# Reuse of the hidden-activation buffers in the expert phase: Vector self-ordering and the `hl_ready` count

A Trainium2 kernel in raw Bass, reviewed for correctness before it was run.

## The reference

~~~python
import numpy as np
import jax
import jax.numpy as jnp
def _softmax(x, axis=-1):
    return jax.nn.softmax(x, axis=axis)
def _gelu(x):
    return jax.nn.gelu(x, approximate=True)
def _silu(x):
    return jax.nn.silu(x)
def _sigmoid(x):
    return jax.nn.sigmoid(x)
def _layernorm(x, axis=-1, eps=1e-05):
    m = jnp.mean(x, axis=axis, keepdims=True)
    v = jnp.var(x, axis=axis, keepdims=True)
    return (x - m) / jnp.sqrt(v + eps)
def _scatter_add(tgt, idx, src, axis=0):
    return tgt.at[idx].add(src)
def _segment_sum(src, seg, n):
    return jax.ops.segment_sum(src, seg, n)
kernel_name = 'mk_recurrent_d1_jaxref_r8_b737e2'
def setup_inputs(seed: int=0):
    np.random.seed(seed)
    _w = jnp.asarray
    def _L0_attn_setup():
        import jax, jax.numpy as jnp
        import numpy as np
        import math
        EMB = 256
        HEADS = 16
        HEAD_DIM = EMB // HEADS
        SCALE = math.sqrt(HEAD_DIM)
        def srms_norm(x, eps_min=1e-12):
            d = x.shape[-1]
            xf = x.astype(jnp.float32)
            norm = jnp.linalg.norm(xf * (1.0 / math.sqrt(d)), axis=-1, keepdims=True)
            norm = jnp.maximum(norm, eps_min)
            return (xf / norm).astype(x.dtype)
        key = jax.random.key(seed)
        ks = jax.random.split(key, 6)
        x = jax.random.normal(ks[0], (4, 512, EMB), dtype=jnp.float32)
        std = 1.0 / math.sqrt(EMB)
        Wq = jax.random.normal(ks[1], (EMB, EMB), dtype=jnp.float32) * std
        Wk = jax.random.normal(ks[2], (EMB, EMB), dtype=jnp.float32) * std
        Wv = jax.random.normal(ks[3], (EMB, EMB), dtype=jnp.float32) * std
        Wu = jax.random.normal(ks[4], (EMB, EMB), dtype=jnp.float32) * std
        Wo = jax.random.normal(ks[5], (EMB, EMB), dtype=jnp.float32) * std
        return {'x': x, 'Wq': Wq, 'Wk': Wk, 'Wv': Wv, 'Wu': Wu, 'Wo': Wo}
    _L0_attn_in = _L0_attn_setup()
    def _L0_ffn_setup():
        import jax, jax.numpy as jnp
        import numpy as np
        TOP_K = 4
        def _silu_and_mul(gu):
            g, u = jnp.split(gu, 2, axis=-1)
            return jax.nn.silu(g) * u
        key = jax.random.key(seed)
        ks = jax.random.split(key, 7)
        H, E, I, Is = (256, 16, 176, 704)
        s = 0.02
        return {'hidden_states': jax.random.normal(ks[0], (4, 128, H), dtype=jnp.float32), 'gate_w': jax.random.normal(ks[1], (E, H), dtype=jnp.float32) * s, 'sgate_w': jax.random.normal(ks[2], (1, H), dtype=jnp.float32) * s, 'w13': jax.random.normal(ks[3], (E, 2 * I, H), dtype=jnp.float32) * s, 'w2': jax.random.normal(ks[4], (E, H, I), dtype=jnp.float32) * s, 'shared_gate_up_w': jax.random.normal(ks[5], (2 * Is, H), dtype=jnp.float32) * s, 'shared_down_w': jax.random.normal(ks[6], (H, Is), dtype=jnp.float32) * s}
    _L0_ffn_in = _L0_ffn_setup()
    _d = {'L0_attn_x': _L0_attn_in['x'], 'L0_attn_Wq': _L0_attn_in['Wq'], 'L0_attn_Wk': _L0_attn_in['Wk'], 'L0_attn_Wv': _L0_attn_in['Wv'], 'L0_attn_Wu': _L0_attn_in['Wu'], 'L0_attn_Wo': _L0_attn_in['Wo'], 'L0_ffn_gate_w': _L0_ffn_in['gate_w'], 'L0_ffn_sgate_w': _L0_ffn_in['sgate_w'], 'L0_ffn_w13': _L0_ffn_in['w13'], 'L0_ffn_w2': _L0_ffn_in['w2'], 'L0_ffn_shared_gate_up_w': _L0_ffn_in['shared_gate_up_w'], 'L0_ffn_shared_down_w': _L0_ffn_in['shared_down_w']}
    _x0 = _d['L0_attn_x']
    _d['L0_attn_x'] = jax.random.normal(jax.random.fold_in(jax.random.key(seed), 1), (4, 1024, 256), dtype=_x0.dtype)
    del _x0
    return _d
def reference(L0_attn_x, L0_attn_Wq, L0_attn_Wk, L0_attn_Wv, L0_attn_Wu, L0_attn_Wo, L0_ffn_gate_w, L0_ffn_sgate_w, L0_ffn_w13, L0_ffn_w2, L0_ffn_shared_gate_up_w, L0_ffn_shared_down_w):
    def _L0_attn_ref(x, Wq, Wk, Wv, Wu, Wo):
        import jax, jax.numpy as jnp
        import numpy as np
        import math
        EMB = 256
        HEADS = 16
        HEAD_DIM = EMB // HEADS
        SCALE = math.sqrt(HEAD_DIM)
        def srms_norm(x, eps_min=1e-12):
            d = x.shape[-1]
            xf = x.astype(jnp.float32)
            norm = jnp.linalg.norm(xf * (1.0 / math.sqrt(d)), axis=-1, keepdims=True)
            norm = jnp.maximum(norm, eps_min)
            return (xf / norm).astype(x.dtype)
        B, L, D = x.shape
        H, dh = (HEADS, HEAD_DIM)
        q = (x @ Wq).reshape(B, L, H, dh).transpose(0, 2, 1, 3)
        k = (x @ Wk).reshape(B, L, H, dh).transpose(0, 2, 1, 3)
        v = (x @ Wv).reshape(B, L, H, dh).transpose(0, 2, 1, 3)
        u = (x @ Wu).reshape(B, L, H, dh).transpose(0, 2, 1, 3)
        q = jax.nn.relu(q) / SCALE
        k = jax.nn.relu(k) / SCALE
        u = jax.nn.silu(u)
        kv = jnp.einsum('bhlk,bhlv->bhkv', k, v)
        out = jnp.einsum('bhlk,bhkv->bhlv', q, kv)
        out = srms_norm(out) * u
        out = out.transpose(0, 2, 1, 3).reshape(B, L, D)
        return out @ Wo
    def _L0_ffn_ref(hidden_states, gate_w, sgate_w, w13, w2, shared_gate_up_w, shared_down_w):
        import jax, jax.numpy as jnp
        import numpy as np
        TOP_K = 4
        def _silu_and_mul(gu):
            g, u = jnp.split(gu, 2, axis=-1)
            return jax.nn.silu(g) * u
        B, S, H = hidden_states.shape
        x = hidden_states.reshape(-1, H)
        E = gate_w.shape[0]
        shared = _silu_and_mul(x @ shared_gate_up_w.T) @ shared_down_w.T
        shared = shared * jax.nn.sigmoid(x @ sgate_w.T)
        router_logits = x @ gate_w.T
        routing_weights = jax.nn.softmax(router_logits.astype(jnp.float32), axis=-1)
        topk_w, topk_ids = jax.lax.top_k(routing_weights, TOP_K)
        def body(acc, ew):
            w13_e, w2_e, e = ew
            coef = jnp.sum(jnp.where(topk_ids == e, topk_w, 0.0), axis=-1)
            h = _silu_and_mul(x @ w13_e.T)
            acc = acc + (h @ w2_e.T).astype(jnp.float32) * coef[:, None]
            return (acc, None)
        init = jnp.zeros((x.shape[0], H), dtype=jnp.float32)
        sparse_out, _ = jax.lax.scan(body, init, (w13, w2, jnp.arange(E)))
        out = shared + sparse_out.astype(x.dtype)
        return out.reshape(B, S, H)
    x = L0_attn_x
    xn = _layernorm(x, axis=-1)
    s = _L0_attn_ref(xn, L0_attn_Wq, L0_attn_Wk, L0_attn_Wv, L0_attn_Wu, L0_attn_Wo)
    g = _silu(_L0_ffn_ref(xn, L0_ffn_gate_w, L0_ffn_sgate_w, L0_ffn_w13, L0_ffn_w2, L0_ffn_shared_gate_up_w, L0_ffn_shared_down_w))
    x = x + s * g
    return x
_drawn_inputs = setup_inputs
def setup_inputs(seed=0):
    import zlib
    import numpy as np
    out = dict(_drawn_inputs(seed))
    spreads = {}
    factors = {'L0_attn_Wq': 8.0,
     'L0_attn_Wk': 8.0,
     'L0_attn_Wv': 8.0,
     'L0_attn_Wu': 8.0,
     'L0_attn_Wo': 8.0,
     'L0_ffn_gate_w': 8.0,
     'L0_ffn_sgate_w': 8.0,
     'L0_ffn_w13': 8.0,
     'L0_ffn_w2': 8.0,
     'L0_ffn_shared_gate_up_w': 8.0,
     'L0_ffn_shared_down_w': 8.0}
    for name, (base, spread) in spreads.items():
        noise = np.random.default_rng([zlib.crc32(name.encode()), seed]).standard_normal(out[name].shape)
        drawn = base * np.exp(spread * noise) if base else spread * noise
        out[name] = jnp.asarray(drawn.astype(out[name].dtype))
    for name, factor in factors.items():
        out[name] = (out[name] * factor).astype(out[name].dtype)
    return out
~~~

## The kernel before

This version failed with a data race:

~~~text
RaceCondition: Single-core race (core 0)
WRITE(h0) without proper synchronization with prior op READ(h0) which is DVE instruction #827, but this WRITE is only synchronized with DVE instructions through #826.
Prior Instruction I-1694 : DVE TensorTensor wait:S[e_hh_ready]>=R[DVE_tmp_1691] out=[dt.float32r@h0_lo_set:[[256, 128], [1, 256]]] in=[dt.float32@h0_set:[[256, 128], [1, 256]], dt.float32@h0_hi_set:[[256, 128], [1, 256]]] op=AluOpType.subtract 
Current Instruction I-1713 : DVE TensorTensor wait:S[e_sg_ready]>=R[DVE_tmp_1710] out=[dt.float32@h0_set:[[256, 128], [1, 256]]] in=[dt.float32@psU_set:[[512, 128], [1, 256]], dt.float32@sg0_set:[[256, 128], [1, 256]]] op=AluOpType.mult 
~~~

~~~python
from contextlib import ExitStack
import concourse.bass as bass
from concourse import mybir
ALU = mybir.AluOpType
ACT = mybir.ActivationFunctionType
AX = mybir.AxisListType
F32 = mybir.dt.float32
R32 = mybir.dt.float32r
I32 = mybir.dt.int32
P = 128
H = 256
KC = H // P
T = 256
S = T // P
HEAD = 16
E = 16
I = 176
SHARED = 4
NE = E + SHARED
IR = I - P
EPS = 1e-5
NONE = -3.0e38
MAGIC = float(0x5F3759DF)
CK, CV, CU, CG, CQ = 0, 256, 512, 768, 786
NG = CQ - CG
NPROJ = CQ + 256
NUP = 3 * P
CD = KC * NUP
NW = CD + 2 * H
def build(nc, x, wproj, wo, wffn, consts, out):
    NT = out.shape[0] // P
    NU = NT // S
    NB = 4
    UB = NU // NB
    TB = UB * S
    with ExitStack() as top:
        def psum(name, ctx):
            return ctx.enter_context(nc.psum_tensor(name, [P, 512], F32))
        def sem(name, ctx):
            return ctx.enter_context(nc.semaphore(name))
        def sb(name, shape, dt, ctx):
            return ctx.enter_context(nc.sbuf_tensor(name, shape, dt))
        xT_hi = sb("xT_hi", [P, KC, NU * T], R32, top)
        xT_lo = sb("xT_lo", [P, KC, NU * T], R32, top)
        s_sb = sb("s_sb", [P, NT, H], F32, top)
        coef = sb("coef", [P, NT, NE], F32, top)
        x_v = x.rearrange("(n s p) h -> n p s h", s=S, p=P)
        out_v = out.rearrange("(n s p) h -> n p s h", s=S, p=P)
        attention(nc, top, sb, psum, sem, x_v, wproj, wo, consts, xT_hi, xT_lo, s_sb, coef, NT, NB, UB, TB)
        with ExitStack() as mid:
            acc = sb("acc", [P, NT, H], F32, mid)
            experts(nc, sb, psum, sem, wffn, xT_hi, xT_lo, coef, acc, NU)
            finish(nc, sb, sem, x_v, s_sb, acc, out_v, NU)
def rsqrt_steps(nc, link, v, vh, i32, y, t):
    link(nc.vector.tensor_scalar(i32, v.bitcast(I32), 1, None, ALU.logical_shift_right))
    nc.vector.tensor_scalar(vh, v, -0.5, None, ALU.mult)
    link(nc.vector.tensor_scalar(y.bitcast(I32), i32, -1.0, MAGIC, ALU.mult, ALU.add))
    for _ in range(4):
        link(nc.vector.tensor_tensor(t, vh, y, ALU.mult))
        link(nc.vector.tensor_tensor(t, t, y, ALU.mult))
        link(nc.vector.scalar_tensor_tensor(out=y, in0=t, scalar=1.5, in1=y, op0=ALU.add, op1=ALU.mult))
RSQRT_LINKS = 14
def attention(nc, top, sb, psum, sem, x_v, wproj, wo, consts, xT_hi, xT_lo, s_sb, coef, NT, NB, UB, TB):
    with ExitStack() as ctx:
        ident = sb("ident", [P, P], F32, ctx)
        mask = sb("mask", [P, P], F32, ctx)
        wp_raw = sb("wp_raw", [P, KC * NPROJ], F32, ctx)
        wp_hi = sb("wp_hi", [P, KC, NPROJ], R32, ctx)
        wp_lo = sb("wp_lo", [P, KC, NPROJ], R32, ctx)
        wo_raw = sb("wo_raw", [P, KC * H], F32, ctx)
        wo_hi = sb("wo_hi", [P, KC, H], R32, ctx)
        wo_lo = sb("wo_lo", [P, KC, H], R32, ctx)
        xin = sb("xin", [P, 2, S, H], F32, ctx)
        xn = sb("xn", [P, 2, S, H], F32, ctx)
        xs_hi = sb("xs_hi", [P, 2, KC, T], R32, ctx)
        xs_lo = sb("xs_lo", [P, 2, KC, T], R32, ctx)
        stats = sb("stats", [P, S, 6], F32, ctx)
        mv = sb("mv", [P, S, 2], F32, ctx)
        var = sb("var", [P, S], F32, ctx)
        varh = sb("varh", [P, S], F32, ctx)
        vari = sb("vari", [P, S], I32, ctx)
        rstd = sb("rstd", [P, S], F32, ctx)
        vart = sb("vart", [P, S], F32, ctx)
        k_hi = sb("k_hi", [P, S, H], R32, ctx)
        k_lo = sb("k_lo", [P, S, H], R32, ctx)
        v_hi = sb("v_hi", [P, S, H], R32, ctx)
        v_lo = sb("v_lo", [P, S, H], R32, ctx)
        q_hi = sb("q_hi", [P, KC, UB * T], R32, ctx)
        q_lo = sb("q_lo", [P, KC, UB * T], R32, ctx)
        kvm = sb("kvm", [P, KC, P], F32, ctx)
        kv_hi = sb("kv_hi", [P, KC, P], R32, ctx)
        kv_lo = sb("kv_lo", [P, KC, P], R32, ctx)
        u_sb = sb("u_sb", [P, TB, H], F32, ctx)
        sq = sb("sq", [P, 2, H], F32, ctx)
        ms = sb("ms", [P, TB * HEAD], F32, ctx)
        msh = sb("msh", [P, TB * HEAD], F32, ctx)
        msi = sb("msi", [P, TB * HEAD], I32, ctx)
        mst = sb("mst", [P, TB * HEAD], F32, ctx)
        rn = sb("rn", [P, TB * HEAD], F32, ctx)
        at = sb("at", [P, 2, H], F32, ctx)
        aT_hi = sb("aT_hi", [P, 2, KC, P], R32, ctx)
        aT_lo = sb("aT_lo", [P, 2, KC, P], R32, ctx)
        lg = sb("lg", [P, TB, 25], F32, ctx)
        top8 = sb("top8", [P, TB, 8], F32, ctx)
        rp = sb("rp", [P, TB, 24], F32, ctx)
        lga = sb("lga", [P, NT, 17], F32, ctx)
        rpa = sb("rpa", [P, NT, E], F32, ctx)
        lmax = sb("lmax", [P, NT], F32, ctx)
        ex = sb("ex", [P, NT, E], F32, ctx)
        den = sb("den", [P, NT], F32, ctx)
        gt = sb("gt", [P, NT], F32, ctx)
        psX = psum("psX", ctx)
        psKV = [psum(f"psKV{i}", ctx) for i in range(2)]
        psUG = [psum(f"psUG{i}", ctx) for i in range(2)]
        psQ = psum("psQ", ctx)
        psA = [psum(f"psA{i}", ctx) for i in range(2)]
        psT = [psX, psQ]
        s_w = sem("a_w", ctx)
        w_hi_done = sem("a_w_hi", ctx)
        w_done = sem("a_w_done", ctx)
        x_in = [sem(f"a_x_in{i}", ctx) for i in range(2)]
        x_copied = [sem(f"a_x_copied{i}", ctx) for i in range(2)]
        xn_ready = sem("a_xn_ready", ctx)
        xT_ps = sem("a_xT_ps", ctx)
        xh_ready = sem("a_xh_ready", ctx)
        xs_ready = sem("a_xs_ready", ctx)
        kv_ps = sem("a_kv_ps", ctx)
        kvh_ready = sem("a_kvh_ready", ctx)
        kvl_ready = sem("a_kvl_ready", ctx)
        ug_ps = sem("a_ug_ps", ctx)
        u_ready = sem("a_u_ready", ctx)
        q_ps = sem("a_q_ps", ctx)
        qh_ready = sem("a_qh_ready", ctx)
        unit_out = sem("a_unit_out", ctx)
        kva_ps = sem("a_kva_ps", ctx)
        kvb_ready = sem("a_kvb_ready", ctx)
        o_ps = sem("a_o_ps", ctx)
        sq_ready = sem("a_sq_ready", ctx)
        p_done = sem("a_p_done", ctx)
        at_ready = sem("a_at_ready", ctx)
        aT_ps = sem("a_aT_ps", ctx)
        ah_ready = sem("a_ah_ready", ctx)
        as_ready = sem("a_as_ready", ctx)
        s_ps = sem("a_s_ps", ctx)
        s_done = sem("a_s_done", ctx)
        d_ready = sem("a_d_ready", ctx)
        ex_ready = sem("a_ex_ready", ctx)
        dve_own = sem("a_dve_own", ctx)
        dve_passed = sem("a_dve_passed", ctx)
        def f32(ap):
            return ap.bitcast(F32)
        with nc.Block() as block:
            @block.sync
            def _(sp):
                for p in range(2):
                    sp.sem_inc(x_copied[p], 16)
                sp.dma_start(ident[:, :], consts[:, 0:P]).then_inc(s_w, 16)
                sp.dma_start(xin[:, 0], x_v[0]).then_inc(x_in[0], 16)
                sp.dma_start(wp_raw[:, :], wproj).then_inc(s_w, 16)
                sp.dma_start(xin[:, 1], x_v[1]).then_inc(x_in[1], 16)
                sp.dma_start(mask[:, :], consts[:, P:2 * P]).then_inc(s_w, 16)
                sp.dma_start(wo_raw[:, :], wo).then_inc(s_w, 16)
                with sp.Fori(0, NB) as b:
                    for u in range(UB):
                        n, p = b * UB + u, u % 2
                        sp.wait_ge(xs_ready, n + 1)
                        sp.dma_start(f32(xT_hi[:, :, bass.ds(n * T, T)]), f32(xs_hi[:, p])).then_inc(x_copied[p], 16)
                        sp.dma_start(f32(xT_lo[:, :, bass.ds(n * T, T)]), f32(xs_lo[:, p])).then_inc(x_copied[p], 16)
                        sp.wait_ge(xn_ready, n + 1)
                        sp.dma_start(xin[:, p], x_v[bass.ds(n + 2, 1)].rearrange("o p s h -> p (o s) h")).then_inc(x_in[p], 16)
                for p in range(2):
                    sp.wait_ge(x_copied[p], 32 * (NB * UB // 2) + 16)
                    sp.wait_ge(x_in[p], 16 * (NB * UB // 2 + 1))
            @block.scalar
            def _(act):
                nc.scalar.sem_inc(s_done, 1)
                act.wait_ge(s_w, 64)
                nc.scalar.copy(wp_hi[:, :, :].rearrange("p k n -> p (k n)"), wp_raw[:, :])
                nc.scalar.copy(wo_hi[:, :, :].rearrange("p k n -> p (k n)"), wo_raw[:, :]).then_inc(w_hi_done, 1)
                act.wait_ge(xT_ps, 1)
                nc.scalar.copy(xs_hi[:, 0].rearrange("p k t -> p (k t)"), psX[:, :]).then_inc(xh_ready, 1)
                with act.Fori(0, NB) as b:
                    for u in range(UB):
                        n, p = b * UB + u, u % 2
                        for s in range(S):
                            act.wait_ge(kv_ps, n * S + s + 1)
                            nc.scalar.activation(k_hi[:, s], psKV[s][:, 0:H], ACT.Relu)
                            nc.scalar.copy(v_hi[:, s], psKV[s][:, H:2 * H]).then_inc(kvh_ready, 1)
                        act.wait_ge(xT_ps, n + 2)
                        act.wait_ge(x_copied[1 - p], b * (32 * UB // 2) + 32 * ((u + 1) // 2) + 16)
                        nc.scalar.copy(xs_hi[:, 1 - p].rearrange("p k t -> p (k t)"), psX[:, :]).then_inc(xh_ready, 1)
                        for s in range(S):
                            act.wait_ge(ug_ps, n * S + s + 1)
                            nc.scalar.activation(u_sb[:, u * S + s, :], psUG[s][:, 0:H], ACT.Silu).then_inc(u_ready, 1)
                        act.wait_ge(q_ps, n + 1)
                        nc.scalar.activation(q_hi[:, :, u * T:(u + 1) * T],
                                             psQ[:, :].rearrange("p (k t) -> p k t", k=KC), ACT.Relu).then_inc(qh_ready, 1)
                    for t in range(TB):
                        act.wait_ge(o_ps, b * TB + t + 1)
                        nc.scalar.activation(sq[:, t % 2], psKV[t % 2][:, 0:H], ACT.Square).then_inc(sq_ready, 1)
                    def head_out(t):
                        act.wait_ge(s_ps, b * TB + t + 1)
                        nc.scalar.copy(s_sb[:, bass.ds(b * TB + t, 1), :].rearrange("p o h -> p (o h)"),
                                       psUG[t % 2][:, 0:H]).then_inc(s_done, 1)
                    for t in range(TB):
                        act.wait_ge(aT_ps, b * TB + t + 1)
                        nc.scalar.copy(aT_hi[:, t % 2].rearrange("p k t -> p (k t)"), psT[t % 2][:, 0:H]).then_inc(ah_ready, 1)
                        if t:
                            head_out(t - 1)
                    head_out(TB - 1)
                act.wait_ge(d_ready, 1)
                nc.scalar.activation(ex[:, :, :], ex[:, :, :], ACT.Exp)
                nc.scalar.activation(gt[:, :], lga[:, :, 0], ACT.Tanh, scale=0.5).then_inc(ex_ready, 1)
            @block.vector
            def _(dve):
                count = [0, 0]
                def link(ins):
                    ins.then_inc(dve_own, 1)
                    count[1] += 1
                    dve.wait_ge(dve_own, count[0] + count[1])
                def normalise(m_in, p):
                    dve.wait_ge(x_in[p], m_in)
                    for s in range(S):
                        last = nc.vector.bn_stats(stats[:, s, :], xin[:, p, s, :])
                    link(last)
                    dve.sem_inc(dve_passed, 1)
                    for s in range(S):
                        last = nc.vector.bn_aggr(mv[:, s, :], stats[:, s, :])
                    link(last)
                    link(nc.vector.tensor_scalar(var[:, :], mv[:, :, 1], EPS, None, ALU.add))
                    rsqrt_steps(nc, link, var[:, :], varh[:, :], vari[:, :], rstd[:, :], vart[:, :])
                    for s in range(S):
                        last = nc.vector.tensor_scalar(xn[:, p, s, :], xin[:, p, s, :], mv[:, s, 0:1],
                                                       rstd[:, s:s + 1], ALU.subtract, ALU.mult)
                    last.then_inc(xn_ready, 1)
                def split_x(p):
                    nc.vector.tensor_tensor(xs_lo[:, p].rearrange("p k t -> p (k t)"), psX[:, :],
                                            f32(xs_hi[:, p].rearrange("p k t -> p (k t)")), ALU.subtract).then_inc(xs_ready, 1)
                nc.vector.sem_inc(unit_out, 1)
                nc.vector.memset(lg[:, :, :], NONE)
                normalise(16, 0)
                dve.wait_ge(w_hi_done, 1)
                nc.vector.tensor_tensor(wp_lo[:, :, :].rearrange("p k n -> p (k n)"), wp_raw[:, :],
                                        f32(wp_hi[:, :, :].rearrange("p k n -> p (k n)")), ALU.subtract)
                nc.vector.tensor_tensor(wo_lo[:, :, :].rearrange("p k n -> p (k n)"), wo_raw[:, :],
                                        f32(wo_hi[:, :, :].rearrange("p k n -> p (k n)")), ALU.subtract).then_inc(w_done, 1)
                dve.wait_ge(xh_ready, 1)
                split_x(0)
                normalise(16, 1)
                LINKS0 = count[1]
                links_per_seq = UB * (3 + RSQRT_LINKS) + 2 + (1 + RSQRT_LINKS) + 1 + 3
                with dve.Fori(0, NB) as b:
                    count[0], count[1] = LINKS0 + b * links_per_seq, 0
                    for u in range(UB):
                        n, p = b * UB + u, u % 2
                        for s in range(S):
                            dve.wait_ge(kvh_ready, n * S + s + 1)
                            nc.vector.scalar_tensor_tensor(out=k_lo[:, s], in0=psKV[s][:, 0:H], scalar=0.0,
                                                           in1=f32(k_hi[:, s]), op0=ALU.max, op1=ALU.subtract)
                            nc.vector.tensor_tensor(v_lo[:, s], psKV[s][:, H:2 * H], f32(v_hi[:, s]),
                                                    ALU.subtract).then_inc(kvl_ready, 1)
                        dve.wait_ge(xh_ready, n + 2)
                        split_x(1 - p)
                        for s in range(S):
                            dve.wait_ge(u_ready, n * S + s + 1)
                            nc.vector.tensor_copy(lg[:, u * S + s, 0:17], psUG[s][:, H:H + 17])
                        dve.wait_ge(qh_ready, n + 1)
                        nc.vector.scalar_tensor_tensor(out=q_lo[:, :, u * T:(u + 1) * T],
                                                       in0=psQ[:, :].rearrange("p (k t) -> p k t", k=KC), scalar=0.0,
                                                       in1=f32(q_hi[:, :, u * T:(u + 1) * T]),
                                                       op0=ALU.max, op1=ALU.subtract).then_inc(unit_out, 1)
                        normalise(b * (16 * UB // 2) + 16 * (u // 2 + 2), p)
                    dve.wait_ge(kva_ps, b + 1)
                    for c in range(KC):
                        last = nc.vector.tensor_tensor(kvm[:, c], psA[c][:, 0:P], mask[:, :], ALU.mult)
                    link(last)
                    link(nc.vector.tensor_copy(kv_hi[:, :, :], kvm[:, :, :]))
                    nc.vector.tensor_tensor(kv_lo[:, :, :], kvm[:, :, :], f32(kv_hi[:, :, :]), ALU.subtract).then_inc(kvb_ready, 1)
                    for t in range(TB):
                        dve.wait_ge(sq_ready, b * TB + t + 1)
                        last = nc.vector.tensor_reduce(ms[:, t * HEAD:(t + 1) * HEAD],
                                                       sq[:, t % 2].rearrange("p (h d) -> p h d", d=HEAD), AX.X, ALU.add)
                        nc.vector.tensor_tensor(u_sb[:, t, :], psKV[t % 2][:, 0:H], u_sb[:, t, :], ALU.mult).then_inc(p_done, 1)
                        if t == TB - 1:
                            dve.wait_ge(p_done, b * TB + TB)
                    link(nc.vector.tensor_scalar(ms[:, :], ms[:, :], 1.0 / HEAD, 1e-24, ALU.mult, ALU.max))
                    rsqrt_steps(nc, link, ms[:, :], msh[:, :], msi[:, :], rn[:, :], mst[:, :])
                    def split_a(t):
                        dve.wait_ge(ah_ready, b * TB + t + 1)
                        nc.vector.tensor_tensor(aT_lo[:, t % 2].rearrange("p k t -> p (k t)"), psT[t % 2][:, 0:H],
                                                f32(aT_hi[:, t % 2].rearrange("p k t -> p (k t)")),
                                                ALU.subtract).then_inc(as_ready, 1)
                    for t in range(TB):
                        if t >= 2:
                            dve.wait_ge(aT_ps, b * TB + t - 1)
                        nc.vector.tensor_tensor(
                            at[:, t % 2].rearrange("p (h d) -> p h d", d=HEAD),
                            u_sb[:, t, :].rearrange("p (h d) -> p h d", d=HEAD),
                            rn[:, t * HEAD:(t + 1) * HEAD].unsqueeze(2).broadcast_to([P, HEAD, HEAD]),
                            ALU.mult).then_inc(at_ready, 1)
                        if t:
                            split_a(t - 1)
                    split_a(TB - 1)
                    for t in range(TB):
                        last = nc.vector.max(top8[:, t, :], lg[:, t, 1:17])
                    link(last)
                    link(nc.vector.memset(top8[:, :, 4:8], NONE))
                    dve.sem_inc(dve_passed, 1)
                    for t in range(TB):
                        last = nc.vector.match_replace(rp[:, t, :], top8[:, t, :], lg[:, t, 1:25], NONE)
                    link(last)
                    nc.vector.tensor_copy(lga[:, bass.ds(b * TB, TB), :], lg[:, :, 0:17])
                    link(nc.vector.tensor_copy(rpa[:, bass.ds(b * TB, TB), :], rp[:, :, 0:E]))
                    assert count[1] == links_per_seq, count[1]
                count[0], count[1] = LINKS0 + NB * links_per_seq, 0
                lgr = lga[:, :, 1:17]
                link(nc.vector.tensor_reduce(lmax[:, :], lgr, AX.X, ALU.max))
                nc.vector.tensor_tensor(ex[:, :, :], lgr, lmax[:, :].unsqueeze(2).broadcast_to([P, NT, E]),
                                        ALU.subtract).then_inc(d_ready, 1)
                nc.vector.tensor_tensor(rpa[:, :, :], rpa[:, :, :], lgr, ALU.not_equal)
                dve.wait_ge(ex_ready, 1)
                link(nc.vector.tensor_reduce(den[:, :], ex[:, :, :], AX.X, ALU.add))
                link(nc.vector.reciprocal(den[:, :], den[:, :]))
                link(nc.vector.tensor_tensor(ex[:, :, :], ex[:, :, :], rpa[:, :, :], ALU.mult))
                nc.vector.tensor_tensor(coef[:, :, 0:E], ex[:, :, :], den[:, :].unsqueeze(2).broadcast_to([P, NT, E]), ALU.mult)
                for j in range(SHARED):
                    nc.vector.tensor_scalar(coef[:, :, E + j], gt[:, :], 0.5, 0.5, ALU.mult, ALU.add)
            @block.tensor
            def _(pe):
                def transpose_x(p):
                    for k in range(KC):
                        for s in range(S):
                            last = nc.tensor.transpose(psX[:, k * T + s * P:k * T + (s + 1) * P],
                                                       xn[:, p, s, k * P:(k + 1) * P], ident[:, :])
                    last.then_inc(xT_ps, 1)
                def products(out, lhs, rhs):
                    i = 0
                    for k in range(len(lhs)):
                        (ah, al), (bh, bl) = lhs[k], rhs[k]
                        for a, c in ((ah, bh), (ah, bl), (al, bh)):
                            last = nc.tensor.matmul(out, a, c, start=i == 0, stop=i == 3 * len(lhs) - 1)
                            i += 1
                    return last
                def wcols(k, a, n):
                    return wp_hi[:, k, a:a + n], wp_lo[:, k, a:a + n]
                pe.wait_ge(s_w, 64)
                pe.wait_ge(xn_ready, 1)
                transpose_x(0)
                pe.wait_ge(w_done, 1)
                with pe.Fori(0, NB) as b:
                    for u in range(UB):
                        n, p = b * UB + u, u % 2
                        def xcols(k, a, n):
                            return xs_hi[:, p, k, a:a + n], xs_lo[:, p, k, a:a + n]
                        pe.wait_ge(xs_ready, n + 1)
                        for s in range(S):
                            products(psKV[s][:, :], [xcols(k, s * P, P) for k in range(KC)],
                                     [wcols(k, CK, 2 * H) for k in range(KC)]).then_inc(kv_ps, 1)
                        pe.wait_ge(xn_ready, n + 2)
                        transpose_x(1 - p)
                        pe.wait_ge(unit_out, n + 1)
                        if u == 0:
                            pe.wait_ge(s_done, b * TB + 1)
                        for s in range(S):
                            for k in range(KC):
                                (xh, xl), (wh, wl) = xcols(k, s * P, P), wcols(k, CU, H + NG)
                                nc.tensor.matmul(psUG[s][:, 0:H + NG], xh, wh, start=k == 0, stop=False)
                                nc.tensor.matmul(psUG[s][:, 0:H + NG], xh, wl, start=False, stop=False)
                                nc.tensor.matmul(psUG[s][:, H:H + NG], xl, wl[:, H:H + NG], start=False, stop=False,
                                                 skip_group_check=True)
                                last = nc.tensor.matmul(psUG[s][:, 0:H + NG], xl, wh, start=False, stop=k == KC - 1)
                            last.then_inc(ug_ps, 1)
                        for c in range(KC):
                            last = products(psQ[:, c * T:(c + 1) * T], [wcols(k, CQ + c * P, P) for k in range(KC)],
                                            [xcols(k, 0, T) for k in range(KC)])
                        last.then_inc(q_ps, 1)
                        pe.wait_ge(kvl_ready, n * S + S)
                        for s in range(S):
                            for c in range(KC):
                                kk = slice(c * P, (c + 1) * P)
                                for i, (a, v) in enumerate(((k_hi, v_hi), (k_hi, v_lo), (k_lo, v_hi))):
                                    last = nc.tensor.matmul(psA[c][:, 0:P], a[:, s, kk], v[:, s, kk],
                                                            start=u == 0 and s == 0 and i == 0,
                                                            stop=u == UB - 1 and s == S - 1 and i == 2)
                    last.then_inc(kva_ps, 1)
                    pe.wait_ge(kvb_ready, b + 1)
                    for t in range(TB):
                        if t >= 2:
                            pe.wait_ge(p_done, b * TB + t - 1)
                        for c in range(KC):
                            last = products(psKV[t % 2][:, c * P:(c + 1) * P],
                                            [(q_hi[:, c, t * P:(t + 1) * P], q_lo[:, c, t * P:(t + 1) * P])],
                                            [(kv_hi[:, c], kv_lo[:, c])])
                        last.then_inc(o_ps, 1)
                    def head_out(t):
                        pe.wait_ge(as_ready, b * TB + t + 1)
                        if t >= 2:
                            pe.wait_ge(s_done, b * TB + t)
                        products(psUG[t % 2][:, 0:H], [(aT_hi[:, t % 2, k], aT_lo[:, t % 2, k]) for k in range(KC)],
                                 [(wo_hi[:, k], wo_lo[:, k]) for k in range(KC)]).then_inc(s_ps, 1)
                    for t in range(TB):
                        pe.wait_ge(at_ready, b * TB + t + 1)
                        for k in range(KC):
                            last = nc.tensor.transpose(psT[t % 2][:, k * P:(k + 1) * P], at[:, t % 2, k * P:(k + 1) * P],
                                                       ident[:, :])
                        last.then_inc(aT_ps, 1)
                        if t:
                            head_out(t - 1)
                    head_out(TB - 1)
def experts(nc, sb, psum, sem, wffn, xT_hi, xT_lo, coef, acc, NU):
    with ExitStack() as ctx:
        w_raw = sb("w_raw", [P, 2, NW], F32, ctx)
        w_hi = sb("w_hi", [P, 2, NW], R32, ctx)
        w_lo = sb("w_lo", [P, 2, NW], R32, ctx)
        sg0 = sb("sg0", [P, T], F32, ctx)
        sgm = sb("sgm", [P, T], F32, ctx)
        h0 = sb("h0", [P, T], F32, ctx)
        hm = sb("hm", [P, T], F32, ctx)
        h0_hi = sb("h0_hi", [P, T], R32, ctx)
        h0_lo = sb("h0_lo", [P, T], R32, ctx)
        hm_s = sb("hm_s", [P, T], R32, ctx)
        psG = psum("psG", ctx)
        psM = psum("psM", ctx)
        psU = psum("psU", ctx)
        psD = psum("psD", ctx)
        w_in = [sem(f"e_w_in{i}", ctx) for i in range(2)]
        zeroed = sem("e_zeroed", ctx)
        pool_passed = sem("e_pool_passed", ctx)
        wh_done = sem("e_wh_done", ctx)
        w_ready = sem("e_w_ready", ctx)
        up_ps = sem("e_up_ps", ctx)
        sg_ready = sem("e_sg_ready", ctx)
        h_done = sem("e_h_done", ctx)
        hh_ready = sem("e_hh_ready", ctx)
        hl_ready = sem("e_hl_ready", ctx)
        d_ps = sem("e_d_ps", ctx)
        acc_done = sem("e_acc_done", ctx)
        HALF = P // 2
        def f32(ap):
            return ap.bitcast(F32)
        with nc.Block() as block:
            @block.sync
            def _(sp):
                for p in range(2):
                    sp.dma_start(w_raw[:, p], wffn[p]).then_inc(w_in[p], 16)
                with sp.Fori(0, NE // 2 - 1) as e2:
                    for p in range(2):
                        e = e2 * 2 + p
                        sp.wait_ge(w_ready, e + 1)
                        sp.dma_start(w_raw[:, p], wffn[bass.ds(e + 2, 1)].rearrange("o p n -> p (o n)")).then_inc(w_in[p], 16)
            @block.gpsimd
            def _(pool):
                for p in range(2):
                    last = nc.gpsimd.memset(f32(w_lo[HALF:P, p, CD + H:NW]), 0.0)
                last.then_inc(zeroed, 1)
                pool.wait_ge(zeroed, 1)
                with pool.Fori(0, NE // 2) as e2:
                    for p in range(2):
                        e = e2 * 2 + p
                        pool.wait_ge(w_in[p], e2 * 16 + 16)
                        pool.wait_ge(d_ps, e * NU + 1)
                        pool.sem_inc(pool_passed, 1)
                        nc.gpsimd.tensor_copy(w_hi[:, p], w_raw[:, p]).then_inc(wh_done, 1)
                        pool.wait_ge(wh_done, e + 1)
                        nc.gpsimd.tensor_tensor(w_lo[:, p, 0:CD + H], w_raw[:, p, 0:CD + H], f32(w_hi[:, p, 0:CD + H]), ALU.subtract)
                        nc.gpsimd.tensor_tensor(w_lo[0:HALF, p, CD + H:NW], w_raw[0:HALF, p, CD + H:NW],
                                                f32(w_hi[0:HALF, p, CD + H:NW]), ALU.subtract).then_inc(w_ready, 1)
            @block.scalar
            def _(act):
                with act.Fori(0, NE) as e:
                    with act.Fori(0, NU) as t:
                        g = e * NU + t
                        act.wait_ge(up_ps, g * 3 + 1)
                        nc.scalar.activation(sg0[:, :], psG[:, 0:T], ACT.Silu).then_inc(sg_ready, 1)
                        act.wait_ge(up_ps, g * 3 + 2)
                        nc.scalar.activation(sgm[0:HALF, :], psM[0:HALF, 0:T], ACT.Silu).then_inc(sg_ready, 1)
                        act.wait_ge(h_done, g + 2)
                        act.wait_ge(d_ps, g + NU + 1)
                        nc.scalar.copy(h0_hi[:, :], h0[:, :])
                        nc.scalar.copy(hm_s[0:HALF, :], hm[0:HALF, :]).then_inc(hh_ready, 1)
            @block.vector
            def _(dve):
                nc.vector.memset(acc[:, :, :], 0.0).then_inc(acc_done, 1)
                dve.wait_ge(acc_done, 1)
                nc.vector.sem_inc(h_done, 1)
                def hidden(g):
                    dve.wait_ge(up_ps, g * 3 + 3)
                    dve.wait_ge(sg_ready, g * 2 + 2)
                    nc.vector.tensor_tensor(h0[:, :], psU[:, 0:T], sg0[:, :], ALU.mult)
                    nc.vector.tensor_tensor(hm[0:HALF, :], psM[HALF:P, 0:T], sgm[0:HALF, :], ALU.mult).then_inc(h_done, 1)
                    dve.wait_ge(hh_ready, g + 1)
                    nc.vector.tensor_tensor(h0_lo[:, :], h0[:, :], f32(h0_hi[:, :]), ALU.subtract)
                    nc.vector.tensor_tensor(hm_s[HALF:P, :], hm[0:HALF, :], f32(hm_s[0:HALF, :]), ALU.subtract).then_inc(hl_ready, 1)
                def accumulate(e, t):
                    dve.wait_ge(d_ps, e * NU + t + 2 + NU)
                    for s in range(S):
                        a = acc[:, bass.ds(t * S + s, 1), :].rearrange("p o h -> p (o h)")
                        last = nc.vector.scalar_tensor_tensor(
                            out=a, in0=psD[:, s * H:(s + 1) * H],
                            scalar=coef[:, bass.ds(t * S + s, 1), bass.ds(e, 1)].rearrange("p o c -> p (o c)"),
                            in1=a, op0=ALU.mult, op1=ALU.add)
                    last.then_inc(acc_done, 1)
                with dve.Fori(0, NE) as e:
                    hidden(e * NU)
                    with dve.Fori(1, NU) as t:
                        hidden(e * NU + t)
                        accumulate(e, t - 1)
                    accumulate(e, NU - 1)
            @block.tensor
            def _(pe):
                pe.sem_inc(d_ps, NU + 1)
                with pe.Fori(0, NE // 2) as e2:
                    for p in range(2):
                        e = e2 * 2 + p
                        def up(t):
                            g = e * NU + t
                            pe.wait_ge(h_done, g + 1)
                            for c, bank in enumerate((psG, psM, psU)):
                                i = 0
                                for k in range(KC):
                                    a = k * NUP + c * P
                                    xc = (slice(None), k, bass.ds(t * T, T))
                                    for w, xx in ((w_hi, xT_hi), (w_hi, xT_lo), (w_lo, xT_hi)):
                                        last = nc.tensor.matmul(bank[:, 0:T], w[:, p, a:a + P], xx[xc], start=i == 0, stop=i == 5)
                                        i += 1
                                last.then_inc(up_ps, 1)
                        def down(t):
                            g = e * NU + t
                            pe.wait_ge(hl_ready, g + 1)
                            pe.wait_ge(acc_done, g + 1)
                            d0, d1 = slice(CD, CD + H), slice(CD + H, NW)
                            for s in range(S):
                                ss = slice(s * P, (s + 1) * P)
                                ops = ((h0_hi, w_hi, d0), (h0_hi, w_lo, d0), (h0_lo, w_hi, d0),
                                       (hm_s, w_hi, d1), (hm_s, w_lo, d1))
                                for i, (hh, w, d) in enumerate(ops):
                                    last = nc.tensor.matmul(psD[:, s * H:(s + 1) * H], hh[:, ss], w[:, p, d],
                                                            start=i == 0, stop=i == len(ops) - 1)
                            last.then_inc(d_ps, 1)
                        pe.wait_ge(w_ready, e + 1)
                        up(0)
                        with pe.Fori(1, NU) as t:
                            up(t)
                            down(t - 1)
                        down(NU - 1)
def finish(nc, sb, sem, x_v, s_sb, acc, out_v, NU):
    with ExitStack() as ctx:
        xf = sb("xf", [P, 2, S, H], F32, ctx)
        fg = sb("fg", [P, 2, S, H], F32, ctx)
        y = sb("y", [P, 2, S, H], F32, ctx)
        x_in = [sem(f"f_x_in{i}", ctx) for i in range(2)]
        y_out = [sem(f"f_y_out{i}", ctx) for i in range(2)]
        fg_ready = sem("f_fg_ready", ctx)
        prod = sem("f_prod", ctx)
        y_ready = sem("f_y_ready", ctx)
        with nc.Block() as block:
            @block.sync
            def _(sp):
                for p in range(2):
                    sp.sem_inc(y_out[p], 16)
                    sp.dma_start(xf[:, p], x_v[p]).then_inc(x_in[p], 16)
                with sp.Fori(0, NU // 2) as n2:
                    for p in range(2):
                        n = n2 * 2 + p
                        sp.wait_ge(y_ready, n + 3)
                        sp.dma_start(out_v[bass.ds(n, 1)].rearrange("o p s h -> p (o s) h"), y[:, p]).then_inc(y_out[p], 16)
                        sp.dma_start(xf[:, p], x_v[bass.ds(n + 2, 1)].rearrange("o p s h -> p (o s) h")).then_inc(x_in[p], 16)
                for p in range(2):
                    sp.wait_ge(y_out[p], 16 * (NU // 2) + 16)
                    sp.wait_ge(x_in[p], 16 * (NU // 2 + 1))
            @block.scalar
            def _(act):
                with act.Fori(0, NU // 2) as n2:
                    for p in range(2):
                        n = n2 * 2 + p
                        act.wait_ge(y_ready, n + 1)
                        nc.scalar.activation(fg[:, p], acc[:, bass.ds(n * S, S), :], ACT.Silu).then_inc(fg_ready, 1)
            @block.vector
            def _(dve):
                nc.vector.sem_inc(y_ready, 2)
                with dve.Fori(0, NU // 2) as n2:
                    for p in range(2):
                        n = n2 * 2 + p
                        dve.wait_ge(fg_ready, n + 1)
                        nc.vector.tensor_tensor(fg[:, p], fg[:, p], s_sb[:, bass.ds(n * S, S), :], ALU.mult).then_inc(prod, 1)
                        dve.wait_ge(prod, n + 1)
                        dve.wait_ge(x_in[p], n2 * 16 + 16)
                        dve.wait_ge(y_out[p], n2 * 16 + 16)
                        nc.vector.tensor_tensor(y[:, p], fg[:, p], xf[:, p], ALU.add).then_inc(y_ready, 1)
def kernel(**inputs):
    import numpy as np
    import concourse.bacc as bacc
    from concourse.bass_utils import run_bass_kernel_spmd
    a = {k: np.asarray(v) for k, v in inputs.items()}
    x = a["L0_attn_x"]
    B, L, _ = x.shape
    f = x.dtype
    def zeros(*shape):
        return np.zeros(shape, f)
    def by_chunk(w):
        return np.ascontiguousarray(w.reshape(KC, P, -1).transpose(1, 0, 2).reshape(P, -1))
    wproj = by_chunk(np.concatenate([a["L0_attn_Wk"], a["L0_attn_Wv"], a["L0_attn_Wu"], a["L0_ffn_sgate_w"].T,
                                     a["L0_ffn_gate_w"].T, zeros(H, 1), a["L0_attn_Wq"]], 1))
    wo = by_chunk(a["L0_attn_Wo"])
    sgu = a["L0_ffn_shared_gate_up_w"].reshape(2, SHARED, I, H).transpose(1, 0, 2, 3)
    gu = np.concatenate([a["L0_ffn_w13"].reshape(E, 2, I, H), sgu], 0)
    dn = np.concatenate([a["L0_ffn_w2"], a["L0_ffn_shared_down_w"].reshape(H, SHARED, I).transpose(1, 0, 2)], 0)
    guT = gu.transpose(0, 3, 1, 2)
    pad = zeros(NE, H, P // 2 - IR)
    up = np.concatenate([guT[:, :, 0, :P], guT[:, :, 0, P:], pad, guT[:, :, 1, P:], pad, guT[:, :, 1, :P]], 2)
    up = up.reshape(NE, KC, P, NUP).transpose(0, 2, 1, 3).reshape(NE, P, CD)
    dT = dn.transpose(0, 2, 1)
    rest = np.concatenate([dT[:, P:], zeros(NE, P // 2 - IR, H)], 1)
    wffn = np.ascontiguousarray(np.concatenate([up, dT[:, :P], np.concatenate([rest, rest], 1)], 2))
    head = np.arange(P) // HEAD
    consts = np.concatenate([np.eye(P), (head[:, None] == head[None, :]) / float(HEAD)], 1).astype(np.float32)
    xp = np.concatenate([x.reshape(B * L, H), zeros(2 * T, H)], 0)
    nc = bacc.Bacc("TRN2", target_bir_lowering=False, num_devices=1)
    arrays = {"x": xp, "wproj": wproj, "wo": wo, "wffn": wffn, "consts": consts}
    args = [nc.dram_tensor(n, v.shape, mybir.dt.from_np(v.dtype), kind="ExternalInput").ap() for n, v in arrays.items()]
    out = nc.dram_tensor("out", (B * L, H), F32, kind="ExternalOutput").ap()
    build(nc, *args, out)
    r = run_bass_kernel_spmd(nc, [arrays], core_ids=[0])
    return r.results[0]["out"].reshape(B, L, H)
~~~

## The change

The expert loop recomputes `h0` and `hm` for every token unit, and the previous unit's low-part subtractions must finish reading them before they are overwritten. The change makes the Vector engine wait on `hl_ready`, the semaphore its own last subtraction raises, before it writes the next `h0`. A starting credit of one lets the first unit through. The tensor engine's wait in `down` moves up by one to account for that credit.

~~~diff
--- before.py
+++ after.py
@@ -482,11 +482,13 @@
             def _(dve):
                 nc.vector.memset(acc[:, :, :], 0.0).then_inc(acc_done, 1)
                 dve.wait_ge(acc_done, 1)
                 nc.vector.sem_inc(h_done, 1)
+                nc.vector.sem_inc(hl_ready, 1)
                 def hidden(g):
                     dve.wait_ge(up_ps, g * 3 + 3)
                     dve.wait_ge(sg_ready, g * 2 + 2)
+                    dve.wait_ge(hl_ready, g + 1)
                     nc.vector.tensor_tensor(h0[:, :], psU[:, 0:T], sg0[:, :], ALU.mult)
                     nc.vector.tensor_tensor(hm[0:HALF, :], psM[HALF:P, 0:T], sgm[0:HALF, :], ALU.mult).then_inc(h_done, 1)
                     dve.wait_ge(hh_ready, g + 1)
                     nc.vector.tensor_tensor(h0_lo[:, :], h0[:, :], f32(h0_hi[:, :]), ALU.subtract)
@@ -525,9 +527,9 @@
                                         i += 1
                                 last.then_inc(up_ps, 1)
                         def down(t):
                             g = e * NU + t
-                            pe.wait_ge(hl_ready, g + 1)
+                            pe.wait_ge(hl_ready, g + 2)
                             pe.wait_ge(acc_done, g + 1)
                             d0, d1 = slice(CD, CD + H), slice(CD + H, NW)
                             for s in range(S):
                                 ss = slice(s * P, (s + 1) * P)
~~~

## The check

The check is the build for the chip, then a run in the instruction-level simulator with its race detector on. The run must end, and the outputs must be finite and agree with the reference within bounds. The ways it can end:

A. it passes
B. a data race: two accesses to the same memory (SBUF, PSUM or DRAM) that nothing orders, a PSUM bank conflict among them
C. a semaphore race: a wait that different increments can meet, or an increment or clear that is not ordered with a wait and can change what the wait sees
D. deadlock or hang: instructions wait on each other for ever, whether the build finds the cycle, the simulator stops, or the run times out
E. NaN or inf turns up in an output or on the way
F. wrong values: finite, but they differ from the reference by more than the check allows
G. a read of memory that was never written or still holds another tile's data, or an access out of bounds
H. the build refuses the kernel: no space, an operand or instruction that the hardware rules do not allow, or a check of the builder such as low-precision accumulation
I. the chip stops the program with an error

## The review, before the run

Notation: NU = 16, NE = 20, and g = e·16 + t runs from 0 to 319.

**The reported race.** The reads of `h0` and `hm` at g−1 are the `h0_lo` subtract and the `hm_s[HALF:P]` subtract. The second carries `.then_inc(hl_ready, 1)`. With the credit, `hl_ready` is g+1 once unit g−1 is finished. `dve.wait_ge(hl_ready, g + 1)` therefore covers both subtracts before `h0` and then `hm` are written. It also covers the rewrite of `h0_lo`. The Scalar reads of `h0` and `hm` at g−1 were already covered by `hh_ready >= g`, waited on inside the earlier `hidden`.

**The shifted wait.** `down(g)` needs unit g's low parts, at which point `hl_ready` is 1+(g+1) = g+2. The wait is `g + 2`. No other wait uses `hl_ready`. Only Vector raises it, first through `sem_inc` and then in program order, the same shape as `h_done`, whose first waits were passed before the reported race.

**Deadlock.**
- At g = 0 the credit satisfies the new wait. Later it depends only on Vector's own earlier work.
- `hidden(g)` needs `hh_ready` g+1, for which Scalar needs `d_ps >= g+17`, that is `down(g-1)`.
- `down(g-1)` needs `hl_ready` g+1 and `acc_done` g. The latter is `accumulate(g-2)`, which Vector issues before `hidden(g)`. No cycle.
- `accumulate(g)` waits for g+18 = 17+(g+1), which is correct.

**Other buffers on later trips.**
- `h0_hi` and `hm_s[0:HALF]`: Scalar waits for `d_ps >= g+17`, so `down(g-1)` has read them. Vector's writes to `h0_lo` and `hm_s[HALF:P]` follow `hh_ready` and inherit that order.
- `sg0`, `sgm`: rewritten after `up_ps` of unit g, which follows `h_done >= g+1`, so Vector has read them.
- `psG`, `psM`, `psU`: `up(g)` waits for `h_done >= g+1`. Vector's `psM` read waits for both `sg_ready` increments, so Scalar and Vector do not meet in that bank.
- `psD`: `down(g)` waits for `acc_done >= g+1`, i.e. `accumulate(g-1)` is done. The second `start` clears bits only after the first half's group is closed.
- `acc`: the update 16 units earlier is ordered through `acc_done`, PE and `d_ps`. `coef` precedes the memset whose `acc_done` Vector waits on.
- `w_hi`, `w_lo`: Pool for expert e waits for 16e+1, exactly the count after the last `down` of e−2. `w_raw` is reloaded after `w_ready >= e+1`. `w_in[p]` ends at 16+9·16 = 160, the last value Pool needs, with one transfer in flight per semaphore.

**Finish phase.** `y_ready` starts at 2. Scalar's `n+1` means the add of n−2 is done before `fg[:, p]` is rewritten. Sync's `n+3` means the add of n is done. `y_out` ends at 16+8·16 = 144 and `x_in` at 16·9 = 144, matching the last waits. The prefetch reaches unit 17, inside the padded `xp`.

**Layout and values.** Up columns are gate 128, gate rest 48+16, up rest 48+16, up 128, matching `psG`, `psM`, `psU`. The duplicated `rest` rows with zeroed lower `w_lo` give hi·hi, lo·hi and hi·lo once each. The mask's 1/16 supplies both attention scales, and `max(ms/16, 1e-24)` matches the norm floor. Router weights are a full softmax masked to four, not renormalised, as in the reference. The gate logits also add lo·lo, so a top-4 flip is unlikely.

**Uninitialised reads and build.** The unwritten upper halves of `hm` and `sgm` are never read. The change adds one wait of an already used kind and one `sem_inc`, so it gives the build little to refuse.

**Least trust.** `finish` reads `acc` on Scalar with no semaphore from the last `accumulate`, so it relies on the end of the `nc.Block`. The attention-to-experts boundary relies on the same thing for reused memory, and the earlier run crossed it. The output values have also never been compared.

Chances: A 86%, B 5%, C 2%, D 1%, E 1%, F 4%, G 0.5%, H 0.3%, I 0.2%.

Forecast: A

## The result

The version passed the check.

## Why

The earlier run decides the cause. Its message names `h0`: the write in `out=[dt.float32@h0_set` follows the read by the `h0_lo` subtract, DVE #827, and the write was "only synchronized with DVE instructions through #826". The instruction before that subtract in code order is the `hm` multiply, which carries `.then_inc(h_done, 1)`.

That count reached Vector again through the tensor engine: `pe.wait_ge(h_done, g + 1)` in `up`, then `up_ps`, then `dve.wait_ge(up_ps, g * 3 + 3)`. Nothing on that path came after the two subtracts, and Vector's `hh_ready` and `sg_ready` waits brought nothing later either. On the tensor engine `up(t)` precedes `down(t - 1)`, and only `down` waited on `hl_ready`.

By the code, the gap existed on trips t = 1 to 15 of each expert. At t = 0 of a later expert, `accumulate(e, NU - 1)` has already waited for the last `down`, which follows the last subtract. The new wait is needed inside the token loop and redundant at the expert boundary.

**The new wait.** Units run from g = 0 to 319. The second subtract, into `hm_s[HALF:P, :]`, raises `hl_ready` and follows the `h0_lo` subtract on the same engine. With the credit, the count is g+1 once unit g−1 has finished, so `dve.wait_ge(hl_ready, g + 1)` covers both reads. It stands before the `h0` multiply; after that line it would leave the reported pair unordered.

**The credit.** `nc.vector.sem_inc(hl_ready, 1)` lets g = 0 through. Without it, the wait at g = 0 stands before its only increment, which comes later in the same call on the same engine. Vector would wait for its own later instruction for ever (not run). A wait of `g + 2` in `hidden` would block the same way.

**The shifted wait.** `down(g)` needs unit g's low parts, which exist at 1 + (g + 1). Hence `pe.wait_ge(hl_ready, g + 2)`. Left at `g + 1`, it would be met after unit g−1. For t = 1 to 15, `pe.wait_ge(acc_done, g + 1)` would still hold `down(g)`, since `accumulate(g-1)` follows `hidden(g)` on Vector. At t = 0 that count is reached before `hidden(g)`, so the matmuls could read `h0_lo` and the upper half of `hm_s` before unit g writes them (not run). At g = 0 the credit alone would have met it, and `h0_hi`, `h0_lo` and `hm_s` might not yet have been written.

**No new cycle.** `down(g-1)` needs `hl_ready` at g+1, and also `acc_done` at g, which `accumulate(g-2)` supplies before `hidden(g)` starts. The Scalar copy of unit g then gets `act.wait_ge(d_ps, g + NU + 1)` from `down(g-1)`.

**The neighbours.** `h0_hi` and `hm_s[0:HALF]` are rewritten only after that `d_ps` wait, so the previous `down` has read them. Vector's low parts come after `hh_ready` and inherit the order. `psD` is held by `acc_done`, and the weight slots by `pool.wait_ge(d_ps, e * NU + 1)`.

The passing run also covers what the failed run never reached: later experts, `finish` and the comparison of values. The evidence does not separate the three edited lines, because no run has one of them alone. It also does not show whether the missing wait would have given wrong numbers on a chip.

## On a chip

The Trainium skill's "VectorE: DVE Perf Modes" reports stale reads measured for two consecutive Vector instructions without a semaphore, but those are reads after writes; nothing shown tells whether the old write after read would have gone wrong on silicon. The same skill's "ScalarE: Activation LUTs" describes table-based functions with per-function error, so the margin of the Silu, Tanh and Exp results on a chip is open, as is the rounding of the `float32r` high and low parts, on which nothing is shown.

## The review in hindsight

The forecast was right. The deciding step was counting `hl_ready` with the credit: "`hl_ready` is g+1 once unit g−1 is finished" for Vector, and "1+(g+1) = g+2" for the tensor engine. It also checked that the raised wait closes no cycle through `d_ps` and `acc_done`, which is one way for a repair of this kind to fail.

One gap is real but harmless. The review says the wait covers the reads and does not say why the old code lacked that order. The place to show was the tensor loop, where `up(t)` precedes `down(t - 1)`, so for the unit just before, `up_ps` carried `h_done` back to Vector and not `hl_ready`. Naming it would also have shown that t = 0 of later experts was already ordered by `accumulate`.

Its least-trusted places, the `nc.Block` ends before `finish` and after attention, held in the run. It rested the second on the earlier run having got past it, which the failure inside the expert phase supports.

## What to carry to other kernels

When an engine rewrites a buffer that its own earlier instruction read, look for a semaphore raised on completion of that read, or of a later compute instruction of the same engine, and waited on before the write, or for an explicit drain between the two; program order alone did not satisfy the race detector here. When a signal comes back through another engine, check which increment it carries, since one raised before the read proves nothing about it. When a starting credit is added to a semaphore, recount every wait on it, and make sure the first trip can pass while each consumer still waits for its own unit.
